# A change to a kernel

A Trainium2 kernel in raw Bass. Each change is traced through the code before it is run; then its result is given, and at the end why.

## The inputs

From the reference program:

~~~python
kernel_name = 'mk_decoder_preln_d1_seqx_r4_d7d0c3'
~~~

The reference program's inputs, by name, type and shape:

~~~text
x: float32 [16, 256, 256]
ctx_1024: float32 [16, 256, 256]
L0_attn_Wq: float32 [256, 256]
L0_attn_Wk: float32 [256, 256]
L0_attn_Wv: float32 [256, 256]
L0_attn_Wo: float32 [256, 256]
L0_attn_omega: float32 [128, 64]
L0_attn_W1: float32 [256, 1024]
L0_attn_b1: float32 [1024]
L0_attn_W2: float32 [1024, 256]
L0_attn_b2: float32 [256]
L0_attn_gamma: float32 [256]
L0_attn_beta: float32 [256]
L0_xattn_edge_index: int32 [2, 16]
L0_xattn_Wq: float32 [256, 256]
L0_xattn_bq: float32 [256]
L0_xattn_Wk: float32 [256, 256]
L0_xattn_bk: float32 [256]
L0_xattn_Wv: float32 [256, 256]
L0_xattn_bv: float32 [256]
L0_ffn_Wg: float32 [16, 256]
L0_ffn_W1: float32 [16, 256, 176]
L0_ffn_W2: float32 [16, 176, 256]
L0_ffn_W3: float32 [16, 256, 176]
~~~

## The kernel

This version passes the check below. Parts that the changes do not touch are left out, as marked.

~~~python
from contextlib import ExitStack
import concourse.bass as bass
from concourse import mybir
F32 = mybir.dt.float32
F32R = mybir.dt.float32r
I32 = mybir.dt.int32
BF16 = mybir.dt.bfloat16
ALU = mybir.AluOpType
ACT = mybir.ActivationFunctionType
AX_X = mybir.AxisListType.X
P = 128
LN_EPS = 1e-5
ATTN_LN_EPS = 1e6
FEAT_EPS = 1e-6
def decoder(nc, x, ctxT, WqT, WkT, Wv, Wo, omegaT, W1, b1, W2, b2, gamma, beta,
            xWqT, xbq, xWkT, xbk, xWvT, xbv, WgT, E1, E3, E2, out):
    NSEQ, S, D = x.shape
    DC = D // P
    TS = S // P
    NT = NSEQ * TS
    DH, M = omegaT.shape
    H = D // DH
    FF = W1.shape[1]
    FC = FF // P
    NE = WgT.shape[1]
    INTER = E1.shape[2]
    IR = INTER - P
    LO = 64
    TOPK = 2
    SLOT_TILES = NT * TOPK + NE
# ... lines 31 to 35 left out
    ATW = S + P
    assert DC == 2 and TS == 2 and H * P == 512 and M == P and FC == 8
    assert SLOT_TILES <= P and SLOT_TILES % 16 == 0 and IR <= LO and LO + IR <= P
    RW = D + 16
    EXPERT_ROWS = NT * P
    ROW_TILES = NE * NT + 1
# ... lines 42 to 56 stand in the diff
    ADDING = 3
    SURE = SLOT_TILES - GB
    TILES = (NASSIGN + NE * (P - 1)) // P
    LEFT = TILES - SURE
    assert LEFT == GB - 1
    out_rows = out.rearrange("b s d -> (b s) d")
    out_v = out_rows.rearrange("(t p) d -> p t d", p=P)
    with ExitStack() as stack:
        def sb(name, shape, dt=F32):
            return stack.enter_context(nc.sbuf_tensor(name, shape, dt))
        def sem(name):
            return stack.enter_context(nc.semaphore(name))
# ... lines 69 to 80 left out
        before = sb("before", [P, P])
# ... lines 82 to 92 left out
        zero_rows = sb("zero_rows", [P, TS * RW])
# ... lines 94 to 124 left out
        first_round = sb("first_round", [16, GB, GB])
        early_scope = ExitStack()
        def sb1(name, shape, dt=F32, scope=early_scope):
            return scope.enter_context(nc.sbuf_tensor(name, shape, dt))
# ... lines 129 to 132 left out
        X = sb1("X", [P, NT, D])
# ... lines 134 to 140 left out
        up_cols = NE * 2 * INTER
        assert 2 * up_cols <= attn_cols
        w1 = cut(pair("w1", DC * FF), "p (c n) -> p c n", c=DC)
        hT = cut(pair("hT", DC * S), "p (c s) -> p c s", c=DC)
        w2 = cut(pair("w2", FC * D), "p (c n) -> p c n", c=FC)
        hidden_cols = 2 * (DC * FF + DC * S)
        freed_cols = attn_cols + hidden_cols + 2 * FC * D
        assert 3 * up_cols <= attn_cols + hidden_cols
        with ExitStack() as raw_scope:
            raw_wT = sb1("raw_wT", [DH, 2 * H * D + M], F32, raw_scope)
            raw_v, raw_o = (sb1(f"raw_{n}", [P, DC, D], F32, raw_scope) for n in "vo")
# ... lines 152 to 168 stand in the diff
        xn3, xn3T = (sb1(n, [P, TS, D])[:, :, :] for n in ("xn3", "xn3T"))
        xn_attn = sb1("xn_attn", [P, TS * TOPK * RW])
        xn_next, xn = (xn_attn[:, n * TS * D:(n + 1) * TS * D].rearrange("p (t d) -> p t d", t=TS) for n in range(2))
        xrow_full = pr
        nat_q, nat_k = xn3T, pr
        bk_rows = xn3.rearrange("p t d -> p (t d)")[:, 0:DC * P].rearrange("p (c s) -> p c s", c=DC)
        relu_v1 = sb1("relu_v1", [P, 4 * S + TS * H * V1W])
        relu = relu_v1[:, 0:4 * S].rearrange("p (a b s) -> p a b s", a=2, b=2)
        v1 = relu_v1[:, 4 * S:].rearrange("p (t h d) -> p t h d", t=TS, h=H)
        assert TS * TOPK * RW <= 4 * S + TS * H * V1W
        rows_cross = xn_attn[:, :].rearrange("p (t j w) -> p t j w", t=TS, j=TOPK)
# ... lines 180 to 199 stand in the diff
            place[0] += n
            return narrow[:, place[0] - n:place[0]]
        PER = 16 // GB
        hid = carve(2 * 2 * P).rearrange("p (u i) -> p u i", u=2)
        xg = carve(GB * RW).rearrange("p (u w) -> p u w", u=GB)
        edge = carve(2 * RW).rearrange("p (o w) -> p o w", o=2)
        edge_row = carve(2 * SLOT_TILES)[0:1].rearrange("p (o t) -> p o t", o=2)
# ... lines 207 to 219 stand in the diff
        em_loaded, e2_loaded = sem("em_loaded"), sem("e2_loaded")
        part_loaded, part_hi_ready, part_lo_ready, parts_kept = (sem(n) for n in (
            "part_loaded", "part_hi_ready", "part_lo_ready", "parts_kept"))
# ... lines 223 to 227 left out
        split_hi, split_lo, pool_split_lo, b1_ps, b1_ready = (sem(n) for n in (
# ... lines 229 to 247 left out
        wo_ps, y_ready = sem("wo_ps"), sem("y_ready")
        zT_ps, hT_ready = sem("zT_ps"), sem("hT_ready")
        w1_ps, relu_ready, fT_ready = sem("w1_ps"), sem("relu_ready"), sem("fT_ready")
        w2_ps, xb2_ready, x1_ready = sem("w2_ps"), sem("xb2_ready"), sem("x1_ready")
        xn2T_ps, xn2T_ready = sem("xn2T_ps"), sem("xn2T_ready")
        q_ps, qT_ready = sem("q_ps"), sem("qT_ready")
        score_ps, snmax_ready, pr_ready, rsum_ready = (sem(n) for n in (
            "score_ps", "snmax_ready", "pr_ready", "rsum_ready"))
        v2_ps, v2_ready, prT_ps, prT_ready = sem("v2_ps"), sem("v2_ready"), sem("prT_ps"), sem("prT_ready")
# ... lines 257 to 270 left out
        scattered = [sem(f"scattered{u}") for u in range(GB)]
# ... lines 272 to 275 left out
        x2_stored, gates_ready, may_add = (sem(n) for n in (
# ... lines 277 to 279 left out
        N_ATTN_SPLIT = 6
        N_DVE_SPLIT = N_ATTN_SPLIT + 6
        N_POOL_SPLIT = 3
        def buffer_of(r):
            return max(0, r - (NSEQ - 3)) if isinstance(r, int) else 0
        def hold(eng, s, value):
            eng.wait_ge(s, value)
            eng.sem_inc(held)
        def in_turns(eng, turn):
# ... lines 289 to 295 stand in the diff
            turn(NSEQ + 1, None, None, NSEQ - 1, NSEQ - 2, None)
            turn(NSEQ + 2, None, None, None, NSEQ - 1, None)
        def in_groups(step, eng, begin=None):
            for u in range(GB):
                step(u, u, False)
            with eng.Fori(0, (SLOT_TILES // GB - 2) // 2) as g:
# ... lines 302 to 307 left out
            for u in range(LEFT):
                step(SURE + u, u, True)
        def first(n):
# ... lines 311 to 321 stand in the diff
            def load(dst, src, s):
                sp.dma_start(dst, src).then_inc(s, 16)
            def load_x(n):
                if not first(n):
                    sp.wait_ge(x_loaded, n * 16)
                sp.dma_start(X[:, tiles_of(n), :], x_v[:, tiles_of(n), :]).then_inc(x_loaded, 16)
            load_x(0)
            for n, w in enumerate((WqT, WkT)):
                load(raw_wT[:, n * H * D:(n + 1) * H * D].rearrange("p (h d) -> p h d", h=H),
# ... lines 331 to 339 left out
            load(b2_sb[:, :], b2.partition_broadcast(P), ffn_loaded)
            load(raw_xq[:, :, :], xWqT.rearrange("(c p) n -> p c n", p=P), cross_loaded)
            load(raw_xk[:, :, :], xWkT.rearrange("(c p) n -> p c n", p=P), cross_loaded)
            load(raw_xv[:, :, :], xWvT.rearrange("(c p) n -> p c n", p=P), cross_loaded)
            load(bq_sb[:, :], xbq, cross_loaded)
            load(bk_sb[:, :], xbk, cross_loaded)
            load(bv_sb[:, :], xbv.partition_broadcast(P), cross_loaded)
            load(wg_sb[:, :, :], WgT.rearrange("(c p) n -> p c n", p=P), cross_loaded)
# ... lines 348 to 376 stand in the diff
                    if not (isinstance(b, int) and b == NSEQ - 1):
# ... lines 378 to 389 stand in the diff
            sp.wait_ge(x2_stored, 16 * NSEQ)
            sp.wait_ge(zeroed, 16 * (NSEQ + 1))
            sp.wait_ge(plan_ready, 1)
            tiles = [tile_of(s) for s in range(3)]
            sp.wait_ge(placed, NSEQ * 16 * TOPK * TS)
            for s in range(GB):
                tile = tiles[s] if s < len(tiles) else tile_of(s)
                sp.dma_start(xg[:, s, :], row_tiles[:, bass.ds(tile, 1), :].rearrange("p t w -> p (t w)"))\
# ... lines 398 to 403 left out
            def slot_tiles(s, u, last):
                if isinstance(s, int) and s == 1:
                    sp.wait_ge(ranges_ready, 1)
# ... lines 407 to 421 left out
                sp.sem_inc(may_add)
            for u in range(GB):
                sp.wait_ge(scattered[u], 16)
            in_groups(slot_tiles, sp)
        @block.gpsimd
        def _(pool):
# ... lines 428 to 446 left out
            for c in (place0[:, :], carry[:, 0, :]):
                pool.iota(c, pattern=[[NT * P, NE]], base=0, channel_multiplier=0, **fl).then_inc(const_ready, 1)
            pool.iota(row_no[:, :], pattern=[[P, NT]], base=-NT * P, channel_multiplier=1, **fl).then_inc(const_ready, 1)
            pool.iota(round_of[:, :].rearrange("p (g u) -> p g u", u=GB), pattern=[[16, SLOT_TILES // GB], [0, GB]],
                      base=16, channel_multiplier=0, **fl).then_inc(const_ready, 1)
            pool.memset(zero_rows[:, :], 0.0).then_inc(const_ready, 1)
            pool.memset(rows[:, :, :, D + 2:RW], 0.0).then_inc(const_ready, 1)
# ... lines 454 to 463 left out
            def add_bias(seq, row, after, done):
                hold(pool, after, seq + 1)
                xs = X[:, tiles_of(seq), :]
                pool.tensor_tensor(xs, xs, row[:, :].unsqueeze(1).broadcast_to([P, TS, D]), ALU.add).then_inc(done, 1)
            def split_ctx(seq):
# ... lines 469 to 471 left out
                pool.tensor_tensor(ctx[1], ctx_raw, ctx[0].bitcast(F32), ALU.subtract).then_inc(ctx_ready, 1)
# ... lines 473 to 498 left out
            def keep_rows(r):
                kept = (rows, rows_cross, rows_last)[buffer_of(r)]
                if not first(r) and not buffer_of(r):
                    hold(pool, placed, r * 16 * TOPK * TS)
                elif buffer_of(r) == 1:
                    pool.wait_ge(zT_ps, NSEQ)
# ... lines 505 to 510 left out
            def store_rows(r):
                kept = (rows, rows_cross, rows_last)[buffer_of(r)]
# ... lines 513 to 516 left out
                for j in range(TOPK):
                    for t in range(TS):
                        pool.indirect_dma_start(row_dram, bass.IndirectOffsetOnAxis(place_i[:, buffer_of(r), j, t:t + 1], 0),
                                                kept[:, t, j, :], None).then_inc(placed, 16)
            def turn(i, a, f, b, r, nxt):
# ... lines 522 to 527 left out
                if first(i):
                    for c in range(2):
                        half = slice(c * FC // 2, (c + 1) * FC // 2)
                        pool.wait_ge(split_hi, N_ATTN_SPLIT + 2 + (c + 1))
                        pool.tensor_tensor(w2[1][:, half, :], raw_w2[:, half, :], w2[0][:, half, :].bitcast(F32),
                                           ALU.subtract).then_inc(pool_split_lo, 1)
# ... lines 534 to 536 left out
                if isinstance(i, int) and i == 1:
                    pool.wait_ge(pool_split_lo, N_POOL_SPLIT)
                    pool.wait_ge(split_lo, N_DVE_SPLIT)
                    pool.wait_ge(b1_ps, 1)
                    split_ctx(0)
                last_ffn = isinstance(i, int) and i == NSEQ
                last_cross = isinstance(i, int) and i == NSEQ + 1
# ... lines 544 to 549 stand in the diff
                        split_ctx(b + 1)
                if r is not None:
                    keep_rows(r)
# ... lines 553 to 561 stand in the diff
                    root(3, b, eps_ln)
                if r is not None and not last_ffn:
                    store_rows(r)
                if f is not None:
                    root(2, f, eps_ln)
                if last_ffn:
                    root(3, b, eps_ln)
                if a is not None:
                    root(1, a, eps_attn)
# ... lines 571 to 608 stand in the diff
            pool.wait_ge(placed, NSEQ * 16 * TOPK * TS)
            for o in range(2):
                pool.indirect_dma_start(edge[:, o, :], None, row_dram, bass.IndirectOffsetOnAxis(edge_i[:, o:o + 1], 0))\
                    .then_inc(edges_loaded, 16)
            def scatter(s, u):
                hold(pool, sidx_ready, s + 1)
                hold(pool, yg_ready, s + 1)
                hold(pool, may_add, s + 1)
                pool.indirect_dma_start(out_rows, bass.IndirectOffsetOnAxis(sidx[:, u:u + 1], 0), yg[:, u, :], None,
                                        bounds_check=NT * P - 1, oob_is_err=False, compute_op=ALU.add).then_inc(scattered[u], 16)
            in_groups(lambda s, u, last: scatter(s, u), pool)
        @block.tensor
        def _(pe):
# ... lines 622 to 626 left out
            def turn_tiles(bank, src):
                for c in range(DC):
                    for t in range(TS):
                        lo = c * S + t * P
# ... lines 631 to 650 left out
            def fuse(n):
                for c in range(DC):
                    for h in range(H):
                        lo = n * H * D + h * D + c * P
# ... lines 655 to 662 left out
            def turn_cross_weights():
                pe.wait_ge(cross_loaded, 16 * 7)
                for bank, raw in ((6, raw_xq), (7, raw_xk)):
                    for e in range(DC):
                        for c in range(DC):
                            lo = e * D + c * P
# ... lines 669 to 700 left out
            def turn(i, a, f, b, r, nxt):
                last_ffn = isinstance(i, int) and i == NSEQ
# ... lines 703 to 708 left out
                def ffn_in(g, bank):
# ... lines 710 to 713 left out
                    last.then_inc(w1_ps, 1)
                if a is not None:
                    if first(a):
                        pe.wait_ge(split_lo, 4)
# ... lines 718 to 720 left out
                if b is not None:
                    pe.wait_ge(ctx_ready, b + 1)
                    if not last_ffn:
                        by_token(7, ctx, xwv).then_inc(v2_ps, 1)
# ... lines 725 to 747 left out
                if f is not None:
                    if first(f):
                        pe.wait_ge(split_lo, N_DVE_SPLIT)
# ... lines 751 to 754 left out
                if b is not None:
# ... lines 756 to 764 left out
                    last.then_inc(score_ps, 1)
# ... lines 766 to 778 left out
                if a is not None:
                    if f is not None:
                        pe.wait_ge(relu_ready, f * 4 + 2)
                    if first(a):
                        pe.wait_ge(split_lo, N_ATTN_SPLIT)
# ... lines 784 to 789 left out
                if last_ffn:
                    by_token(6, ctx, xwv).then_inc(v2_ps, 1)
# ... lines 792 to 807 left out
                if last_ffn:
                    ffn_out(1, 0, FC).then_inc(w2_ps, 1)
# ... lines 810 to 831 left out
                if a is not None:
                    pe.wait_ge(qpT_ready, a + 1)
                    pe.wait_ge(kpT_ready, a + 1)
                    for h in range(H):
                        mm(ps[:, h, 0:S], kpT[:, h, 0:P], qpT[:, h, :])
                        mm(ps[:, h, S:ATW], kpT[:, h, P:S], qpT[:, h, P:S]).then_inc(aT_ps, 1)
# ... lines 838 to 859 left out
                if first(i):
                    turn_cross_weights()
                    beta_w1(4, FC).then_inc(b1_ps, 1)
# ... lines 863 to 869 left out
                if f is not None and not last_ffn:
                    ffn_out(1, FC - 2, FC).then_inc(w2_ps, 1)
                if b is not None and not last_ffn:
                    router(b, 6)
                if a is not None:
                    pe.wait_ge(attnT_ready, a + 1)
                    by_token(3, attnT, wo).then_inc(wo_ps, 1)
# ... lines 877 to 882 left out
            fuse(1)
            in_turns(pe, turn)
            keep_clock(2, 9)
# ... lines 886 to 892 stand in the diff
                e = expert_at.pop(u, None)
                if e is None:
                    e = nc.values_load_multi_w_load_instructions(
                        expert_i[0:1, bass.ds(s, 1)], engines=[mybir.EngineType.PE], min_val=0, max_val=NE - 1,
                        skip_runtime_bounds_check_because="VectorE limits the expert numbers to 0..NE-1")[1][0]
                if keep:
# ... lines 899 to 905 left out
            def up(s, u):
                e = expert_of(s, u, True)
                def part(x_part, w, c, start, stop):
# ... lines 909 to 924 left out
            def down(s, u):
# ... lines 926 to 929 left out
                def part(hid_part, c, w, rows, start, stop):
# ... lines 931 to 937 left out
                part(1, 1, e2b, LO + IR, False, True).then_inc(e2_ps, 1)
# ... lines 939 to 942 left out
            def slot_tiles(s, u, last):
# ... lines 944 to 948 left out
                if isinstance(s, int) and s == 3:
                    pe.wait_ge(edges_read, 1)
                if not (last and u + 2 >= LEFT):
                    turn_rows(s + 2, (u + 2) % GB)
# ... lines 953 to 959 stand in the diff
            in_groups(slot_tiles, pe, expert_at.clear)
            down(TILES - 1, LEFT - 1)
        @block.scalar
        def _(act):
            def copy(out_, in_):
                return act.activation(out_, in_, ACT.Copy)
            def bank(n):
                return ps[:, n, :].rearrange("p (a b) -> p a b", a=2)
            def copy_next(a):
                act.wait_ge(xnT_ps, a + 1)
                copy(xnT[0], bank(5)).then_inc(xnT_hi, 1)
# ... lines 971 to 976 left out
            for w, raw in ((wv, raw_v), (wo, raw_o)):
                copy(w[0], raw[:, :, :]).then_inc(split_hi, 1)
# ... lines 979 to 985 left out
            for c in range(2):
                half = slice(c * FC // 2, (c + 1) * FC // 2)
                copy(w2[0][:, half, :], raw_w2[:, half, :]).then_inc(split_hi, 1)
            def copy_router_rows(b, bank_no):
                act.wait_ge(xn3T_ps, b + 1)
                copy(xn3T, bank(bank_no)).then_inc(xn3T_ready, 1)
            def turn(i, a, f, b, r, nxt):
                last_ffn = isinstance(i, int) and i == NSEQ
# ... lines 994 to 1009 left out
                def hidden(g, bank_no):
                    act.wait_ge(w1_ps, f * 4 + (g + 1))
# ... lines 1012 to 1020 left out
                def values(seq, bank_no):
                    act.wait_ge(v2_ps, seq + 1)
                    copy(v2[0], bank(bank_no)).then_inc(v2_hi, 1)
                if b is not None:
                    act.wait_ge(xn2T_ps, b + 1)
                    copy(xn2T[0], bank(6)).then_inc(xn2T_hi, 1)
# ... lines 1027 to 1031 left out
                if f is not None:
                    act.wait_ge(zT_ps, f + 1)
                    copy(hT[0], bank(4)).then_inc(hT_hi, 1)
# ... lines 1035 to 1045 left out
                if first(i):
                    act.wait_ge(cross_loaded, 16 * 7)
                    copy(xwv[0], raw_xv[:, :, :]).then_inc(split_hi, 1)
                if f is not None:
                    if first(f):
                        act.wait_ge(split_lo, N_DVE_SPLIT)
# ... lines 1052 to 1086 left out
                if b is not None:
                    act.wait_ge(prT_ps, b + 1)
                    copy(prT[0], bank(7)).then_inc(prT_hi, 1)
                if last_ffn or last_cross:
                    choice_counts(r)
                if a is not None:
                    for n in range(2):
                        act.wait_ge(qpT_ps, a * 2 + (n + 1))
# ... lines 1095 to 1104 stand in the diff
                    copy_router_rows(b, 7)
                if a is not None:
                    act.wait_ge(attnT_ps, a + 1)
                    copy(attnT[0], bank(2)).then_inc(attnT_hi, 1)
                if nxt is not None:
                    copy_next(nxt)
                if first(i):
                    for n, nat in enumerate((nat_q, nat_k)):
                        act.wait_ge(cross_w_ps, n + 1)
                        copy(nat, bank(6 + n)).then_inc(cross_w_ready, 1)
# ... lines 1115 to 1122 left out
            def rows_hi(s, u):
                act.wait_ge(xgT_ps, s + 1)
                copy(xgT[0][:, u % 2], ps[:, u % 2, 0:D].rearrange("p (c s) -> p c s", c=DC)).then_inc(xgT_hi, 1)
# ... lines 1126 to 1132 left out
            def gate_half(s, u):
# ... lines 1134 to 1136 left out
                act.activation(silu[:, u % 2, :], ps[:, 2 + u % 2, 0:INTER], ACT.Silu).then_inc(silu_ready, 1)
# ... lines 1138 to 1143 left out
            def rows_out(s, u):
                if not (isinstance(s, int) and s < GB):
                    act.wait_ge(scattered[u], (s - u) * PER + 16)
# ... lines 1147 to 1166 left out
            for u in range(GB):
                act.wait_ge(scattered[u], 16 * (SLOT_TILES // GB + int(u < LEFT)))
        @block.vector
        def _(dve):
# ... lines 1171 to 1189 left out
            def rest(dst, whole, hi, waits, value, done):
                dve.wait_ge(waits, value)
                dve.tensor_tensor(dst, whole, hi.bitcast(F32), ALU.subtract).then_inc(done, 1)
            def rest_biased(dst, whole, bias, hi, waits, value, done):
# ... lines 1194 to 1204 left out
            def rest_fused(n, w):
                for c in range(DC):
                    dve.wait_ge(split_hi, 2 + 2 * n + c + 1)
                    dve.scalar_tensor_tensor(w[1][:, c, :], ps[:, 2 * n + c, :], PROJ_SCALE,
                                             w[0][:, c, :].bitcast(F32), ALU.mult, ALU.subtract).then_inc(split_lo, 1)
            for n, (w, raw) in enumerate(((wv, raw_v), (wo, raw_o))):
                rest(w[1], raw[:, :, :], w[0], split_hi, n + 1, split_lo)
            rest_fused(0, wq)
            rest_next(0)
            rest_fused(1, wk)
            for c in range(DC):
# ... lines 1216 to 1226 stand in the diff
                def then(ins):
                    step[0] += 1
                    ins.then_inc(chosen, 1)
                    dve.wait_ge(chosen, r * CHOICE_STEPS + step[0])
# ... lines 1231 to 1241 left out
            def gates(r):
# ... lines 1243 to 1248 left out
                kept = (rows, rows_cross, rows_last)[buffer_of(r)]
# ... lines 1250 to 1274 left out
            def first_sum(f):
                dve.wait_ge(w2_ps, f + 1)
# ... lines 1277 to 1281 left out
            def turn(i, a, f, b, r, nxt):
                last_ffn = isinstance(i, int) and i == NSEQ
# ... lines 1284 to 1304 left out
                if last_cross:
                    dve.wait_ge(xn2_ready, b + 1)
                    dve.tensor_tensor(X[:, tiles_of(b), :], X[:, tiles_of(b), :],
                                      bv_sb[:, :].unsqueeze(1).broadcast_to([P, TS, D]), ALU.add).then_inc(xbv_ready, 1)
# ... lines 1309 to 1319 left out
                if b is not None:
# ... lines 1321 to 1328 left out
                    dve.wait_ge(score_ps, b + 1)
                    dve.tensor_reduce(smax[:, :], bank(7), AX_X, ALU.max, negate=True).then_inc(shifted, 1)
                    dve.wait_ge(shifted, b * 4 + 3)
                    dve.tensor_tensor(row_max_of[:, :], smax[:, :], row_bias[:, :], ALU.subtract).then_inc(shifted, 1)
# ... lines 1333 to 1394 left out
                if b is not None:
                    hold(dve, x2_ready, b + 1)
                    ln_stats(3, b, lambda t: x_tile(b, t))
                if last_cross:
                    place_own(r)
                if nxt is not None:
                    dve.wait_ge(xn_kept, nxt)
# ... lines 1402 to 1412 stand in the diff
                    dve.wait_ge(num_ps, a + 1)
                    dve.tensor_scalar(den[:, :, :], num[:, :, :, DH], FEAT_EPS, None, ALU.add).then_inc(den_ready, 1)
                    dve.wait_ge(den_ready, a + 1)
                    dve.reciprocal(rden[:, :, :], den[:, :, :]).then_inc(rden_ready, 1)
                    dve.wait_ge(rden_ready, a + 1)
# ... lines 1418 to 1426 stand in the diff
                if f is not None and not last_ffn:
                    first_sum(f)
                if b is not None and not last_ffn:
                    logits_in(b, 6)
                if a is not None:
                    dve.wait_ge(wo_ps, a + 1)
# ... lines 1433 to 1438 left out
                if first(i):
                    dve.wait_ge(b1_ps, 1)
                    dve.tensor_tensor(b1_sb[:, :], ps[:, 4, 0:FC], b1_sb[:, :], ALU.add).then_inc(b1_ready, 1)
                    dve.wait_ge(cross_w_ps, 3)
                    for row, at in ((bg_sb, slice(D, D + DC)), (brow_sb, slice(D + DC, D + DC + TS)), (wrow, slice(0, D))):
                        dve.tensor_scalar(row[:, :], ps[:, 7, at], SCORE_SCALE, None, ALU.mult).then_inc(split_lo, 1)
                    dve.wait_ge(split_hi, N_ATTN_SPLIT + 6)
                    dve.scalar_tensor_tensor(xwq[1], bank(6), SCORE_SCALE, xwq[0].bitcast(F32),
                                             ALU.mult, ALU.subtract).then_inc(split_lo, 1)
# ... lines 1448 to 1454 left out
            while n < NE:
                dst = cbufs[0]
# ... lines 1457 to 1474 left out
            dve.tensor_scalar(expert_i[:, :], ps[0:1, 1, 0:SLOT_TILES], float(NE - 1), None, ALU.min).then_inc(plan_ready, 1)
# ... lines 1476 to 1502 left out
            def rows_in(s, u):
                dve.wait_ge(xgT_hi, s + 1)
                dve.tensor_tensor(xgT[1][:, u % 2], ps[:, u % 2, 0:D].rearrange("p (c s) -> p c s", c=DC),
                                  xgT[0][:, u % 2].bitcast(F32), ALU.subtract).then_inc(xgT_ready, 1)
            def product(s, u):
# ... lines 1508 to 1510 left out
                dve.tensor_tensor(hid[:, u % 2, P + LO:LO + INTER], ps[:, 2 + u % 2, INTER + P:2 * INTER],
                                  silu[:, u % 2, P:INTER], ALU.mult).then_inc(hid_ready, 1)
            def hidden_in(s, u):
                dve.wait_ge(hidT_hi, s + 1)
                dve.tensor_tensor(hidT[1][:, u % 2], ps[:, 4 + u % 2, 0:2 * P].rearrange("p (c s) -> p c s", c=2),
                                  hidT[0][:, u % 2].bitcast(F32), ALU.subtract).then_inc(hidT_ready, 1)
# ... lines 1517 to 1577 left out
~~~

## The check

Each version is built for the chip and then run in the instruction-level simulator with its race detector on. The run must end, and the outputs must be finite and agree with the reference within bounds. A version can fail by a data race, a semaphore race, a deadlock, NaN or inf, wrong values, a read of memory that it has not written, or a refusal by the build. The simulator fills memory that was never written with NaN and refuses most reads of bytes that still belong to an earlier tile.

## Change 1, to the kernel above

~~~diff
--- before.py
+++ after.py
@@ -42,15 +42,12 @@
     row_dram = nc.dram_tensor("expert_rows", (ROW_TILES * P, RW), F32, kind="Internal").ap()
     row_tiles = row_dram.rearrange("(t p) w -> p t w", p=P)
     row_bands = row_dram[0:NE * EXPERT_ROWS, :].rearrange("(e k p q) w -> p k e (q w)", e=NE, k=NSEQ, p=P)
-    PARTS, FIRST_PART = 11, 4
-    PART = NE * D * INTER // (P * PARTS)
-    assert P * PARTS * PART == NE * D * INTER and FIRST_PART + PARTS == NSEQ - 1
-    def in_parts(w):
-        return w.rearrange("e a b -> (e a b)").rearrange("(p k n) -> p k n", p=P, k=PARTS)
-    expert_raw = (E1, E3, E2)
-    expert_hi, expert_lo = (tuple(nc.dram_tensor(f"{n}_{part}", w.shape, F32R, kind="Internal").ap()
-                                  for n, w in (("expert_up", E1), ("expert_gate", E3), ("expert_down", E2)))
-                            for part in ("hi", "lo"))
+    UP = DC * 2 * INTER
+    up_hi_dram, up_lo_dram = (nc.dram_tensor(f"expert_up_{part}", (P, DC, NE, 2 * INTER), F32R, kind="Internal").ap()
+                              for part in ("hi", "lo"))
+    down_hi_dram, down_lo_dram = (nc.dram_tensor(f"expert_down_{part}", (P, NE, D), F32R, kind="Internal").ap()
+                                  for part in ("hi", "lo"))
+    rest_dram = nc.dram_tensor("expert_down_rest", (LO + IR, NE, D), F32R, kind="Internal").ap()
     x_v = x.rearrange("b (t p) d -> p (b t) d", p=P)
     ctx_v = ctxT.rearrange("b (c p) s -> p b c s", p=P)
     GB = 8
@@ -152,17 +149,18 @@
             raw_w1 = sb1("raw_w1", [P, DC, FF], F32, raw_scope)
             raw_xq = sb1("raw_xq", [P, DC, D], F32, raw_scope)
         fT = cut(pair("fT", FC * S), "p (f s) -> p f s", f=FC)
-        part_raw = sb1("part_raw", [P, 3, PART])
-        part_hi2 = sb1("part_hi2", [P, PART], F32R)
+        part_raw = sb1("part_raw", [P, UP + 2 * D])
+        part_rest_hi = sb1("part_rest_hi", [P, D], F32R)
         xwv = cut(pair("xwv", DC * D), "p (c n) -> p c n", c=DC)
         y = sb1("y", [P, TS, D])[:, :, :]
         attn = y
-        freed_cols += 2 * FC * S + 4 * PART + 2 * DC * D + TS * D
+        freed_cols += 2 * FC * S + UP + 3 * D + 2 * DC * D + TS * D
         with ExitStack() as raw_scope:
             raw_w2 = sb1("raw_w2", [P, FC, D], F32, raw_scope)
             raw_xk, raw_xv = (sb1(f"raw_x{n}", [P, DC, D], F32, raw_scope) for n in "kv")
         xn2T, qT, v2, prT, ctx = (cut(pair(n, DC * S), "p (c s) -> p c s", c=DC) for n in (
             "xn2T", "qT", "v2", "prT", "ctx"))
+        freed_cols += 2 * DC * S
         xwq = cut(pair("xwq", DC * D), "p (c n) -> p c n", c=DC)
         xn2, pr, ctx_raw = (sb1(n, [P, TS, D])[:, :, :] for n in ("xn2", "pr", "ctx_raw"))
         wrow = sb1("wrow", [P, D])
@@ -180,20 +178,16 @@
         rows_last = relu_v1[:, 0:TS * TOPK * RW].rearrange("p (t j w) -> p t j w", t=TS, j=TOPK)
         aT = phi[:, :, :, :].rearrange("p g h m -> p (g h m)")[:, 0:H * ATW].rearrange("p (h s) -> p h s", h=H)
         early_scope.close()
-        assert up_cols <= (PARTS + 1) * TS * D and 3 * up_cols + 3 * NE * D <= freed_cols
-        def weights(kind, dt, scope):
-            def w(name, *shape):
-                return sb1(f"{name}_{kind}", [P, *shape], dt, scope)
-            lo0 = w("e13_lo0", NE, 2 * INTER)
-            w("last_rows", NT * D - up_cols)
-            lo1 = w("e13_lo1", NE, 2 * INTER)
-            hi = w("e13_hi", DC, NE, 2 * INTER)
-            a_hi, b, a_lo = (w(n, NE, D)[:, :, :] for n in ("e2a_hi", "e2b", "e2a_lo"))
-            return (hi[:, :, :, :], (lo0[:, :, :], lo1[:, :, :])), ((a_hi, a_lo), b)
-        (e13_hi, e13_lo), (e2a, e2b) = weights("kept", F32R, stack)
-        (e13_hi_in, e13_lo_in), (e2a_in, e2b_in) = (e13_hi, e13_lo), (e2a, e2b)
+        assert up_cols <= 11 * TS * D and 3 * up_cols + 3 * NE * D <= freed_cols
+        e13_lo0 = sb("e13_lo0", [P, NE, 2 * INTER], F32R)
+        sb("last_rows", [P, NT * D - up_cols])
+        e13_lo1 = sb("e13_lo1", [P, NE, 2 * INTER], F32R)
+        e13_hi = sb("e13_hi", [P, DC, NE, 2 * INTER], F32R)
+        e13_lo = tuple(w[:, :, :] for w in (e13_lo0, e13_lo1))
+        e2a_hi, e2b, e2a_lo = (sb(n, [P, NE, D], F32R)[:, :, :] for n in ("e2a_hi", "e2b", "e2a_lo"))
+        e2a = (e2a_hi, e2a_lo)
+        narrow_cols = 512 + GB * (RW + D) + 2 * RW + (ADDING + 1) * SLOT_TILES + 2 * INTER
         sb("between", [P, freed_cols - 3 * up_cols - 3 * NE * D + 1])
-        narrow_cols = 512 + GB * (RW + D) + 2 * RW + (ADDING + 1) * SLOT_TILES + 2 * INTER
         narrow = sb("narrow", [P, narrow_cols])
         place = [0]
         def carve(n):
@@ -207,13 +201,13 @@
         meeting = carve((ADDING - 1) * SLOT_TILES)[0:1].rearrange("p (k t) -> p k t", k=ADDING - 1)
         yg = carve(GB * D).rearrange("p (u d) -> p u d", u=GB)
         silu = carve(2 * INTER).rearrange("p (u i) -> p u i", u=2)
-        hidT = tuple(sb(f"hidT_{part}", [P, 2, 2, P], F32R)[:, :, :, :] for part in ("hi", "lo"))
-        xgT = tuple(sb(f"xgT_{part}", [P, 2, DC, P], F32R)[:, :, :, :] for part in ("hi", "lo"))
         sidx = sb("sidx", [P, GB], I32)
         tile_i, expert_i = (sb(n, [1, SLOT_TILES], I32) for n in ("tile_i", "expert_i"))
         other_expert = sb("other_expert", [1, ADDING - 1, SLOT_TILES])
         added_need = sb("added_need", [1, ADDING - 1, SLOT_TILES], I32)
         real = sb("real", [1, SLOT_TILES])
+        hidT = tuple(sb(f"hidT_{part}", [P, 2, 2, P], F32R)[:, :, :, :] for part in ("hi", "lo"))
+        xgT = tuple(sb(f"xgT_{part}", [P, 2, DC, P], F32R)[:, :, :, :] for part in ("hi", "lo"))
         ps = stack.enter_context(nc.psum_tensor("ps", [P, 8, 512], F32))
         fuse_loaded, attn_loaded, ffn_loaded, cross_loaded = (sem(n) for n in (
             "fuse_loaded", "attn_loaded", "ffn_loaded", "cross_loaded"))
@@ -289,7 +283,7 @@
             for i in range(3):
                 turn(i, i, i - 1 if i >= 1 else None, i - 2 if i >= 2 else None, None, i + 1)
             turn(3, 3, 2, 1, 0, 4)
-            with eng.Fori(FIRST_PART, NSEQ - 1) as i:
+            with eng.Fori(4, NSEQ - 1) as i:
                 turn(i, i, i - 1, i - 2, i - 3, i + 1)
             turn(NSEQ - 1, NSEQ - 1, NSEQ - 2, NSEQ - 3, NSEQ - 4, None)
             turn(NSEQ, None, NSEQ - 1, NSEQ - 2, NSEQ - 3, None)
@@ -311,11 +305,22 @@
             return isinstance(n, int) and n == 0
         def tiles_of(seq):
             return bass.ds(seq * TS, TS)
-        def splits_part(i):
-            return not isinstance(i, int)
-        def part_his(i):
-            olds = [X[:, tiles_of(i - n), :].rearrange("p t d -> p (t d)").bitcast(F32R) for n in (4, 3)]
-            return *olds, part_hi2[:, :]
+        FIRST_SPLIT, LAST_SPLIT = 1, NSEQ - 1
+        def splits_of(i):
+            if not isinstance(i, int):
+                return ((i - 1, i, (i - 4) * TS, None),)
+            if i == FIRST_SPLIT:
+                return ((0, 0, 12 * TS, None), (NE - 1, 1, 5 * TS, 8 * TS))
+            if FIRST_SPLIT < i <= LAST_SPLIT:
+                return ((i - 1, i, (i - 4 if i >= 4 else 12) * TS, None),)
+            return ()
+        def split_raw(p):
+            raw = part_raw[:, :] if p[3] is None else X[:, p[3]:p[3] + 5, :].rearrange("p t d -> p (t d)")
+            return raw[:, 0:UP], raw[:, UP:UP + D], raw[0:IR, UP + D:UP + 2 * D]
+        def split_hi_of(p):
+            hi = X[:, bass.ds(p[2], 4), :].rearrange("p t d -> p (t d)").bitcast(F32R)
+            rest = part_rest_hi[0:IR, :] if p[3] is None else X[0:IR, p[2] + 4, :].bitcast(F32R)
+            return hi[:, 0:UP], hi[:, UP:UP + D], rest
         block = stack.enter_context(nc.Block())
         @block.sync
         def _(sp):
@@ -348,29 +353,48 @@
             load(ctx_raw, ctx_v[:, 0, :, :], ctx_loaded)
             sp.wait_ge(const_ready, N_CONST)
             sp.dma_start(row_tiles[:, ROW_TILES - 1, :], zero_rows[:, 0:RW]).then_inc(zeroed, 16)
+            sp.dma_start(rest_dram[IR:LO, :, :].bitcast(F32), zero_rows[IR:LO, 0:D].unsqueeze(1).broadcast_to([LO - IR, NE, D]))\
+                .then_inc(parts_kept, 16)
             def clear_band(k):
                 hold(sp, zeroed, (k + 1) * 16)
                 sp.dma_start(row_bands[:, bass.ds(k, 1), :, :].rearrange("p k e w -> p (k e) w"),
                              zero_rows[:, :].unsqueeze(1).broadcast_to([P, NE, TS * RW])).then_inc(zeroed, 16)
-            def load_part(i):
-                hold(sp, x2_stored, (i - 2) * 16)
-                for n, w in enumerate(expert_raw):
-                    sp.dma_start(part_raw[:, n:n + 1, :], in_parts(w)[:, bass.ds(i - FIRST_PART, 1), :])\
-                        .then_inc(part_loaded, 16)
-            def keep_part(i):
-                his = part_his(i)
+            def load_part(i, p):
+                e = bass.ds(p[0], 1)
+                raw_up, raw_a, raw_b = split_raw(p)
+                raw_up = raw_up.rearrange("p (c n i) -> p c n i", c=DC, n=2)
+                for n, w in enumerate((E1, E3)):
+                    load(raw_up[:, :, n, :], w[e, :, :].rearrange("e (c p) i -> p (e c) i", p=P), part_loaded)
+                load(raw_a, E2[e, 0:P, :].rearrange("e p d -> p (e d)"), part_loaded)
+                load(raw_b, E2[e, P:INTER, :].rearrange("e p d -> p (e d)"), part_loaded)
+            def keep_part(p):
+                e = bass.ds(p[0], 1)
+                his, los = split_hi_of(p), split_raw(p)
+                def keep(dst, src):
+                    sp.dma_start(dst.bitcast(F32), src).then_inc(parts_kept, 16)
                 for n in range(3):
-                    hold(sp, part_lo_ready, (i - FIRST_PART) * 3 + (n + 1))
-                    for kept, piece in ((expert_hi, his[n].bitcast(F32)), (expert_lo, part_raw[:, n, :])):
-                        sp.dma_start(in_parts(kept[n]).bitcast(F32)[:, bass.ds(i - FIRST_PART, 1), :], piece.unsqueeze(1))\
-                            .then_inc(parts_kept, 16)
-                hold(sp, parts_kept, (i - (FIRST_PART - 1)) * (6 * 16))
+                    hold(sp, part_lo_ready, p[1] * 3 + (n + 1))
+                    if n == 0:
+                        for dst, src in ((up_hi_dram, his[0].bitcast(F32)), (up_lo_dram, los[0])):
+                            keep(dst[:, :, e, :].rearrange("p c e i -> p c (e i)"), src.rearrange("p (c i) -> p c i", c=DC))
+                    elif n == 1:
+                        for dst, src in ((down_hi_dram, his[1].bitcast(F32)), (down_lo_dram, los[1])):
+                            keep(dst[:, e, :].rearrange("p e d -> p (e d)"), src)
+                    else:
+                        for lo, src in ((0, his[2].bitcast(F32)), (LO, los[2])):
+                            keep(rest_dram[lo:lo + IR, e, :].rearrange("p e d -> p (e d)"), src)
             def turn(i, a, f, b, r, nxt):
                 last_ffn = isinstance(i, int) and i == NSEQ
+                splits = splits_of(i)
                 if nxt is not None:
                     load_x(nxt)
-                if splits_part(i):
-                    load_part(i)
+                if isinstance(i, int) and i == FIRST_SPLIT:
+                    sp.wait_ge(b1_ps, 1)
+                    sp.wait_ge(split_lo, N_DVE_SPLIT)
+                elif splits and not (isinstance(i, int) and i < 4):
+                    hold(sp, x2_stored, (i - 2) * 16)
+                for p in splits:
+                    load_part(i, p)
                 if a is not None:
                     clear_band(a)
                 if b is not None:
@@ -378,12 +402,12 @@
                         sp.wait_ge(ctx_ready, b + 1)
                         sp.dma_start(ctx_raw, ctx_v[:, bass.ds(b + 1, 1), :, :]
                                      .rearrange("p b c s -> p (b c) s")).then_inc(ctx_loaded, 16)
-                    if last_ffn:
-                        pass
                     sp.wait_ge(x2_ready, b + 1)
                     sp.dma_start(out_v[:, tiles_of(b), :], X[:, tiles_of(b), :]).then_inc(x2_stored, 16)
-                if splits_part(i):
-                    keep_part(i)
+                for p in splits:
+                    keep_part(p)
+                if splits:
+                    hold(sp, parts_kept, (i + 1) * (6 * 16) + 16)
             in_turns(sp, turn)
             def tile_of(s):
                 return sp.value_load(tile_i[0:1, bass.ds(s, 1)], min_val=0, max_val=ROW_TILES - 1)
@@ -544,6 +568,8 @@
                 last_turn = isinstance(i, int) and i == NSEQ + 2
                 if b is not None and not last_cross:
                     add_bias(b, bv_sb, xn2_ready, xbv_ready)
+                    if last_ffn:
+                        load_experts_up()
                     if not (isinstance(b, int) and b == NSEQ - 1):
                         hold(pool, v2_ps, b + 1)
                         pool.wait_ge(score_ps, b + 1)
@@ -553,9 +579,7 @@
                 if r is not None and not last_ffn and not buffer_of(r):
                     place_rows(r)
                 if last_cross:
-                    for u in range(GB):
-                        pool.dma_start(first_round[:, u, :], x[0, 0:16, u * GB:(u + 1) * GB])\
-                            .then_inc(scattered[u], 16)
+                    load_experts_down()
                 if nxt is not None:
                     root(0, nxt, eps_ln)
                 if b is not None and not last_ffn:
@@ -571,38 +595,29 @@
                 if last_ffn:
                     place_rows(r)
                     store_rows(r)
+            def load(dst, src, s):
+                pool.dma_start(dst, src).then_inc(s, 16)
+            def load_experts_up():
+                pool.wait_ge(parts_kept, NE * 6 * 16 + 16)
+                pool.wait_ge(wo_ps, NSEQ)
+                load(e13_lo[0], up_lo_dram[:, 0], em_loaded)
+                load(e13_lo[1], up_lo_dram[:, 1], em_loaded)
+                load(e13_hi[:, 0], up_hi_dram[:, 0], em_loaded)
+                pool.wait_ge(w1_ps, NSEQ * 4)
+                load(e13_hi[:, 1], up_hi_dram[:, 1], em_loaded)
+            def load_experts_down():
+                pool.wait_ge(w2_ps, NSEQ)
+                pool.wait_ge(score_ps, NSEQ)
+                load(e2a[0], down_hi_dram, e2_loaded)
+                load(e2b[0:LO + IR], rest_dram, e2_loaded)
+                load(e2a[1], down_lo_dram, e2_loaded)
             root(0, 0, eps_ln)
+            for u in range(GB):
+                pool.dma_start(first_round[:, u, :], x[0, 0:16, u * GB:(u + 1) * GB])\
+                    .then_inc(scattered[u], 16)
             pool.wait_ge(ffn_loaded, 16 * 6)
             pool.wait_ge(cross_loaded, 16 * 7)
             in_turns(pool, turn)
-            def loadp(dst, src, s):
-                pool.dma_start(dst, src).then_inc(s, 16)
-            def load_up(dst, parts, c):
-                for n in range(2):
-                    loadp(dst[:, :, n * INTER:(n + 1) * INTER],
-                         parts[n][:, c * P:(c + 1) * P, :].rearrange("e p i -> p e i"), em_loaded)
-            def load_experts_early():
-                pool.wait_ge(parts_kept, PARTS * 6 * 16)
-                load_up(e13_lo_in[0], expert_lo, 0)
-            def load_experts_up():
-                pool.wait_ge(wo_ps, NSEQ)
-                load_up(e13_lo_in[1], expert_lo, 1)
-                load_up(e13_hi_in[:, 0], expert_hi, 0)
-                pool.wait_ge(w1_ps, NSEQ * 4)
-                load_up(e13_hi_in[:, 1], expert_hi, 1)
-            def load_experts_down():
-                pool.wait_ge(w2_ps, NSEQ)
-                loadp(e2a_in[0], expert_hi[2][:, 0:P, :].rearrange("e p d -> p e d"), e2_loaded)
-                loadp(e2b_in[IR:LO], zero_rows[IR:LO, 0:D].bitcast(F32R).unsqueeze(1).broadcast_to([LO - IR, NE, D]), e2_loaded)
-                for lo, w in ((0, expert_hi[2]), (LO, expert_lo[2])):
-                    loadp(e2b_in[lo:lo + IR], w[:, P:INTER, :].rearrange("e p d -> p e d"), e2_loaded)
-            def load_experts_last():
-                pool.wait_ge(v2_ps, NSEQ)
-                loadp(e2a_in[1], expert_lo[2][:, 0:P, :].rearrange("e p d -> p e d"), e2_loaded)
-            load_experts_early()
-            load_experts_up()
-            load_experts_down()
-            load_experts_last()
             pool.wait_ge(x2_ready, NSEQ)
             pool.memset(hid, 0.0).then_inc(hid_zero, 1)
             pool.wait_ge(row_ready, 2)
@@ -886,7 +901,7 @@
             pe.wait_ge(row_ready, 1)
             mm(ps[0:1, 1, 0:P], expert_of_tile[:, :], ident[:, :])
             mm(ps[0:1, 1, P:2 * P], row_g[:, :], ident[:, :]).then_inc(expert_ps, 1)
-            pe.wait_ge(em_loaded, 16 * 8)
+            pe.wait_ge(em_loaded, 16 * 4)
             pe.wait_ge(plan_ready, 1)
             expert_at = {}
             def expert_of(s, u, keep):
@@ -953,7 +968,7 @@
                 if not (last and u + 1 >= LEFT):
                     up(s + 1, (u + 1) % GB)
                 if isinstance(s, int) and s == 1:
-                    pe.wait_ge(e2_loaded, 16 * 5)
+                    pe.wait_ge(e2_loaded, 16 * 3)
                 if not first(s):
                     down(s - 1, (u - 1) % GB)
                 turn_hidden(s, u)
@@ -1095,10 +1110,10 @@
                         last = act.activation(qpT[:, 2 * n:2 * n + 2, :], bank(n), ACT.Identity,
                                               bias=feat_eps[:, 0:1], scale=PHI_SCALE)
                     last.then_inc(qpT_ready, 1)
-                if splits_part(i):
-                    hold(act, part_loaded, (i - (FIRST_PART - 1)) * (3 * 16))
-                    for n, hi in enumerate(part_his(i)):
-                        copy(hi, part_raw[:, n, :]).then_inc(part_hi_ready, 1)
+                for p in splits_of(i):
+                    hold(act, part_loaded, (p[1] + 1) * (4 * 16))
+                    for hi, raw in zip(split_hi_of(p), split_raw(p)):
+                        copy(hi, raw).then_inc(part_hi_ready, 1)
                 if b is not None and not last_ffn:
                     if last_cross:
                         act.wait_ge(logit_ps, b)
@@ -1216,11 +1231,10 @@
                 dve.wait_ge(split_hi, N_ATTN_SPLIT + (c + 1))
                 dve.scalar_tensor_tensor(w1[1][:, c, :], raw_w1[:, c, :], gam_sb[:, c:c + 1],
                                          w1[0][:, c, :].bitcast(F32), ALU.mult, ALU.subtract).then_inc(split_lo, 1)
-            def part_rest(i, n):
-                hi = part_his(i)[n]
-                hold(dve, part_hi_ready, (i - FIRST_PART) * 3 + (n + 1))
-                dve.tensor_tensor(part_raw[:, n, :].bitcast(F32R), part_raw[:, n, :], hi.bitcast(F32), ALU.subtract)\
-                    .then_inc(part_lo_ready, 1)
+            def part_rest(p, n):
+                raw, hi = split_raw(p)[n], split_hi_of(p)[n]
+                hold(dve, part_hi_ready, p[1] * 3 + (n + 1))
+                dve.tensor_tensor(raw.bitcast(F32R), raw, hi.bitcast(F32), ALU.subtract).then_inc(part_lo_ready, 1)
             CHOICE_STEPS = 4 + 1 + 4
             def choose(r, j, scores):
                 step = [j * 5]
@@ -1402,11 +1416,11 @@
                     ln_apply(0, nxt, lambda t: x_tile(nxt, t), xn_next, xn_ready)
                 if last_ffn:
                     ln_apply(2, f, lambda t: x_tile(f, t), xn2, xn2_ready)
+                for p in splits_of(i)[0:1]:
+                    part_rest(p, 0)
                 if b is not None:
                     if not first(b):
                         dve.wait_ge(rows_kept, b)
-                    if splits_part(i):
-                        part_rest(i, 0)
                     ln_apply(3, b, lambda t: x_tile(b, t), xn3, xn3_ready)
                 if a is not None:
                     num = ps[:, 0:TS, 0:H * V1W].rearrange("p t (h d) -> p t h d", h=H)
@@ -1418,9 +1432,12 @@
                     dve.tensor_tensor(attn.rearrange("p t (h d) -> p t h d", h=H), num[:, :, :, 0:DH],
                                       rden[:, :, :].unsqueeze(3).broadcast_to([P, TS, H, DH]), ALU.mult)\
                         .then_inc(attn_ready, 1)
-                    if splits_part(i):
-                        part_rest(i, 1)
-                        part_rest(i, 2)
+                    for p in splits_of(i)[0:1]:
+                        part_rest(p, 1)
+                        part_rest(p, 2)
+                    for p in splits_of(i)[1:]:
+                        for n in range(3):
+                            part_rest(p, n)
                     rest(attnT[1], bank(2), attnT[0], attnT_hi, a + 1, attnT_ready)
                 if nxt is not None:
                     rest_next(nxt)
~~~

### Trace

1. The diff, in order.
   - Hunk 1: the part-wise DRAM copies become up/down/rest copies by expert.
   - Hunk 2: `part_raw` becomes [P, UP+2D]. `part_hi2` [P, PART] becomes `part_rest_hi` [P, D]. `freed_cols` changes.
   - Hunks 3, 4: kept weights are allocated directly, `hidT`/`xgT` move, and the up_cols assertion tightens.
   - Hunks 5, 6: the Fori starts at literal 4. `splits_of`, `split_raw` and `split_hi_of` use X tiles as scratch.
   - Hunks 7, 8: SP loads and keeps splits, with new counts on `part_loaded` and `parts_kept` and a zero fill of `rest_dram`.
   - Hunks 9 to 11: Pool's expert loads move into turns NSEQ and NSEQ+1, and the first_round DMAs move to the start.
   - Hunks 12, 13: PE waits em_loaded 64 and e2_loaded 48.
   - Hunks 14 to 17: Act and DVE split loops.

2. Constants. The old assertion FIRST_PART + PARTS == NSEQ - 1 gives NSEQ = 16. DC = TS = 2 give D = S = 256, and NT = 32. H*P = 512 gives H = 4 and DH = 64. M = 128 and FF = 1024. SLOT_TILES % 16 == 0 and the old bound up_cols <= 12*512 with INTER > 128 give NE = 16. Then 11*128*PART = 16*256*INTER makes INTER a multiple of 11. The new assertion `up_cols <= 11 * TS * D` asks INTER <= 176, and X[.., 5 tiles] = 1280 columns suits INTER = 176: UP = 704, UP+2D = 1216.

3. Are all experts split once? i=1 gives expert 0 (index 0) and 15 (index 1). i=2 gives expert 1 (index 2), i=3 expert 2 (index 3), i=4..14 experts 3..13, i=15 expert 14 (index 15). `part_loaded` gains 4*16 per split, and Act waits (p[1]+1)*64. `parts_kept` has one zero fill plus six DMAs per split: 208 after i=1, 304 after i=2, 400 after i=3, 1552 after i=15. Pool waits 16*96+16 = 1552. All totals agree; the hold at the end of each turn is a full total, so it means every DMA so far has landed.

4. Does X scratch meet live sequences? i=1 to 3 use tiles 24..27. i=1 also uses 10..14 and 16..20. SP loads sequence 5 (tiles 10, 11) in turn 4, after the `parts_kept` hold of turn 3. At i=14 the hi tiles are 20..23 (sequences 10, 11), behind x2_stored 12*16. At i=15 they are 22..25 (sequences 11, 12), behind 13*16. Act's copy follows part_loaded, which follows that hold. X itself is closed.

5. Expert loads. up_cols = 5632 equals 22 X tiles, exactly the bound. Four DMAs feed em_loaded (64) and three feed e2_loaded (48). `rest_dram` has 64+48 = 112 rows: 0..47 hi, 48..63 zero, 64..111 lo, all written before 1552 is reached. `e2b[0:LO + IR]` is also 112 rows. The early wait of Pool on w1_ps 64 needs work of PE and Act for f=15; nothing printed shows it depending on later Pool work of turn 16, though many lines there are left out.

6. first_round DMAs add 16 to each `scattered[u]` before the turns. SP's later wait for 16 and the scatter totals see the same counts. Closed.

7. Now the allocation of hunk 2. The first raw_scope opens after the w2 pair and closes before `fT`, so everything after it starts at its base. Columns from that base: raw_wT 2*4*256+128 = 2176, so 0..2176; raw_v 2176..2688; raw_o 2688..3200; raw_w1 (2*1024) 3200..5248; raw_xq (2*256) 5248..5760.
   Over them, old: fT 0..4096, part_raw 1536 to 5632, part_hi2 512 to 6144, xwv 6144..7168.
   New: fT 0..4096, part_raw 4096..5312, part_rest_hi 5312..5568, xwv 5568..6592, y 6592..7104.
   The sum 7104 matches the new `freed_cols` term 4096+704+768+1024+512, which treats these as contiguous.

8. So `xwv` formerly started past the end of raw_xq at 5760. It now starts 192 columns inside it, on chunk 1, columns 64..255. A smaller INTER would only move it lower. Is raw_xq dead when xwv is written?

9. Writer: Act in turn 0, `if first(i): act.wait_ge(cross_loaded, 16 * 7)` then `copy(xwv[0], raw_xv[:, :, :])`. This waits for loads only, not for a reader of raw_xq. Reader: PE in turn 0, `turn_cross_weights()`, over `((6, raw_xq), (7, raw_xk))`, called in the `if first(i)` near the end of the turn. Before it PE does `pe.wait_ge(qpT_ready, a + 1)`.

10. `last.then_inc(qpT_ready, 1)` on Act comes later in turn 0 than the xwv copy. The Trainium skill's ScalarE queue is strict FIFO, so the copy goes before the increment that lets PE reach the transposes. On every schedule PE therefore transposes xWqT with 192 columns of chunk 1 replaced by values of xWvT. If `pair` places its low half first, it is the Pool write of that half that lands there instead; its line is left out. The high half is the natural reading.

11. Is part_raw over raw_w1 and raw_xq guarded? SP waits b1_ps 1 and split_lo 12 before the first load. PE raises b1_ps after `turn_cross_weights()`, so those DMAs come after the raw reads. This guard covers part_raw and part_rest_hi only; xwv is written a turn earlier and no wait covers it.

12. What follows from the overlap? Bank 6 gets a partly foreign Wq, `nat_q` copies it, and xwq and the row terms are formed from it. Values are finite, since raw_xv holds real weights. The cross-attention scores change for every sequence, and with them x2, the router's choice and the expert output. The write and read have an order through qpT_ready, so wrong values fit better than a race, though a race report on that pair is possible if same-engine order is not counted.

13. Weighing. The split counts, X scratch and expert loads close. The certain fault is xwv[0] sliding onto raw_xq once `part_raw` and `part_hi2` shrank, read by PE after being overwritten. The forecast is finite, wrong outputs; second is a race on the same bytes.

Verdict before the run: it gives wrong values (chance of passing: 14 in 100).

### Result

The version failed with a semaphore race.

~~~text
SemaphoreRace: Activation (I-5916) waits for semaphore $106 part_loaded >= 64, which can be met by SP (I-84) (incremented it to 16), SP (I-85) (incremented it to 32), SP (I-86) (incremented it to 48), SP (I-87) (incremented it to 64) and also by SP (I-88) (incremented it to 80), SP (I-89) (incremented it to 96), SP (I-90) (incremented it to 112), SP (I-91) (incremented it to 128): on hardware the wait may pass after either.
~~~

## Trying a fix

Activation I-5916 waits for `part_loaded` >= 64. SP I-84 to I-87 bring it to 16, 32, 48 and 64; I-88 to I-91 bring it to 128. `splits_of` gives two splits at turn 1, and `load_part` issues four DMAs for each. SP has no wait between them, so increments of the second split can fill the first count while expert 0's bytes are missing. Step 3 checked only totals. The second split's loads can be held until the first four completions; a wait on SP there leaves every count alone. Later turns are separated by the `parts_kept` hold. Steps 7 to 10 give a second fault, which this message does not show: `xwv` at 5568 lies on `raw_xq`, which ends at 5760. Widening `part_raw` and `freed_cols` by D moves `xwv` to 5824.

~~~diff
--- before.py
+++ after.py
@@ -150,10 +150,10 @@
             raw_xq = sb1("raw_xq", [P, DC, D], F32, raw_scope)
         fT = cut(pair("fT", FC * S), "p (f s) -> p f s", f=FC)
-        part_raw = sb1("part_raw", [P, UP + 2 * D])
+        part_raw = sb1("part_raw", [P, UP + 3 * D])
         part_rest_hi = sb1("part_rest_hi", [P, D], F32R)
         xwv = cut(pair("xwv", DC * D), "p (c n) -> p c n", c=DC)
         y = sb1("y", [P, TS, D])[:, :, :]
         attn = y
-        freed_cols += 2 * FC * S + UP + 3 * D + 2 * DC * D + TS * D
+        freed_cols += 2 * FC * S + UP + 4 * D + 2 * DC * D + TS * D
         with ExitStack() as raw_scope:
             raw_w2 = sb1("raw_w2", [P, FC, D], F32, raw_scope)
@@ -395,4 +395,6 @@
                     hold(sp, x2_stored, (i - 2) * 16)
                 for p in splits:
+                    if p[3] is not None:
+                        sp.wait_ge(part_loaded, 4 * 16)
                     load_part(i, p)
                 if a is not None:
~~~

The increments to 80 and above now follow the four that Activation counts, so the wait has one meaning. SP waits only on its own loads, so no cycle arises. The extra 256 columns clear `raw_xq` and keep `narrow` at its place relative to `qT`; the early tensors stay 320 columns below their old total. The main risk is a fault in the moved expert loads, whose dependencies run through lines left out. Chance of passing: 62 in 100.

The patched version passed the check.

The run confirms the patched version under the check; it was not run on a chip. The SP wait cures the race: the second split's four loads now start only after the first four have completed, so those two batches no longer overlap. Moving `xwv` 256 columns up clears `raw_xq` by 64, but no run tested that hunk alone, so the overlap's wrong values remain unobserved.

## Why change 1 failed

A wait for a count is safe against an increment that it did not count when that increment is ordered after the wait, or after the increments that were counted. The last four of the eight loads of turn 1 had neither order. The Trainium skill's DMA page says why: each 16 is made up of separate engine completions, which two DMAs in flight can mix.

In the old kernel, each turn inside the `Fori` loop loaded one batch of three DMAs, and the other turns loaded none. The `parts_kept` hold at the end of `keep_part` kept SP there until that batch had been split and stored, so no later batch was in flight.

A chip can be harmed: the same page reports stale data on trn2 from two DMAs sharing a semaphore. Act could then split bytes of `part_raw` that have not landed.

The trace in hindsight. Step 3 went wrong. It set down "`part_loaded` gains 4*16 per split, and Act waits (p[1]+1)*64" and closed with "All totals agree". These totals are right. The error was to let them settle the wait for 64 in the middle of turn 1, as if a cumulative count showed which DMAs have landed. The two-entry tuple for `FIRST_SPLIT`, the SP loop with no hold between its trips, and the wait for 64 with 128 in flight were all printed. Step 13 repeated the error with "The split counts, X scratch and expert loads close". Its verdict therefore named wrong values, with a race on the overlapped bytes second, and the run reported a semaphore race on `part_loaded` instead.

The overlap of steps 7 to 10 recounts correctly from the printed allocations, with two halves for each `pair`, whose own lines are left out: `raw_xq` ends at column 5760 and `xwv` starts at 5568. It is a likely second fault, and no run showed its wrong values, since the first run stopped at the semaphore race. In the old kernel `xwv` started at 6144; in the patched version it starts at 5824, clear of `raw_xq` again.

To carry over. When a change puts two batches of DMAs in flight on one semaphore, compare each wait with everything that may already be issued on it. Either the wait counts both batches, or the second batch is held until the first has completed, or the second batch gets a semaphore of its own. Matching totals at the end of a turn do not settle a wait in the middle.
